# A change to a kernel

A Trainium2 kernel in raw Bass. Each change is traced through the code before it is run; then its result is given, and at the end why.

## The inputs

From the reference program:

~~~python
kernel_name = 'mk_flamingo_gated_d2_seqx_r4_423b48'
~~~

The reference program's inputs, by name, type and shape:

~~~text
x: float32 [8, 256, 512]
ctx_2048: float32 [8, 256, 512]
mask_BxS2_bk0: bool [8, 256]
g_xattn: float32 [2]
g_ffn: float32 [2]
L0_xattn_ssm_kernel: float32 [32, 512]
L0_xattn_D: float32 [32]
L0_ffn_w1: float32 [1408, 512]
L0_ffn_w2: float32 [1408, 512]
L0_ffn_w3: float32 [512, 1408]
L1_ffn_w1: float32 [2048, 512]
L1_ffn_w2: float32 [2048, 512]
L1_ffn_w3: float32 [512, 2048]
~~~

## The kernel

This version passes the check below. Parts that the changes do not touch are left out, as marked.

~~~python
from contextlib import ExitStack
import concourse.bass as bass
from concourse import mybir
ALU = mybir.AluOpType
ACT = mybir.ActivationFunctionType
F32 = mybir.dt.float32
BF16 = mybir.dt.bfloat16
FP16 = mybir.dt.float16
U8 = mybir.dt.uint8
AX = mybir.AxisListType
P = 128
MAGIC = 1.5 * 2.0 ** 23
# ... lines 13 to 17 left out
GSIZE = 64
def flamingo_two_layers(nc, x, ctx_in, mask, g_xattn, g_ffn, ssm, dskip, a_w1, a_w2, a_w3, b_w1, b_w2, b_w3, out):
    B, C, L = x.shape
    H = ssm.shape[0]
    E = C // H
    LB = L // P
    HALVES = C // P
    NT = B * HALVES
    FA = a_w1.shape[0]
    FB = b_w1.shape[0]
    JA, JB = FA // P, FB // P
# ... lines 29 to 35 left out
    with ExitStack() as ctx:
# ... lines 37 to 46 left out
        magic = sb("magic", [P, 2])
# ... lines 48 to 102 left out
        b_wT = [view(S0, [LB, FB], FP16), view(S0 + LB * FB // 2, [LB, FB], FP16),
# ... lines 104 to 108 left out
        fa_h = [view(o + s * FA, [FA]) for s in range(2)]
        o += 2 * FA
        fa_t = [view(o + s * FA, [FA]) for s in range(2)]
# ... lines 112 to 114 left out
        fa_s = [view(o + s * 512, [512]) for s in range(2)]
# ... lines 116 to 120 left out
        fa_qT = [view(o + s * L // 2, [LB, P], BF16) for s in range(2)]
# ... lines 122 to 124 left out
        fa_ti = [view(o + s * FA // 2, [FA], BF16) for s in range(2)]
        o += FA
        sm = view(o, [2, 16])
# ... lines 128 to 156 left out
        NGX, NGH = L // GSIZE, FB // GSIZE
        o = S1
        fb_h = [view(o + s * FB, [FB]) for s in range(2)]
        o += 2 * FB
        fb_t = [view(o + s * FB, [FB]) for s in range(2)]
        o += 2 * FB
        fb_hT = [view(o + s * FB, [2, JB, P], FP16) for s in range(2)]
# ... lines 164 to 166 left out
        fb_sm = view(o, [2, 16])
# ... lines 168 to 170 left out
        fb_gh = [view(o + s * 4 * NGH, [4, NGH]) for s in range(2)]
# ... lines 172 to 187 left out
        psum = ctx.enter_context(nc.psum_tensor("psum", [P, 8, 512], F32))
        def bank(i):
            return psum[:, i, :]
# ... lines 191 to 227 left out
        def wait_apart(eng, s, value):
            eng.wait_ge(s, value)
            eng.sem_inc(s_pass, 1)
# ... lines 231 to 261 left out
        with nc.Block() as block:
# ... lines 263 to 274 left out
            def _(pool):
# ... lines 276 to 278 left out
                nc.gpsimd.memset(magic[:, 0:1], MAGIC).then_inc(s_const, 1)
                nc.gpsimd.memset(magic[:, 1:2], -MAGIC).then_inc(s_const, 1)
# ... lines 281 to 345 left out
            def _(dve):
# ... lines 347 to 358 left out
                def normed(i, first):
                    for k in range(4):
                        if not first:
                            dve.wait_ge(s_xtp, i * 4 + (k - 3))
                        nc.vector.tensor_scalar(backwards(xh_l[k]),
                                                x_sb[:, i * 4 + k, :].rearrange("p (l c) -> p l c", c=P),
                                                mv[:, i * 4 + k, 0:1], rstd[:, bass.ds(i * 4 + k, 1)],
                                                ALU.subtract, ALU.mult).then_inc(s_xh, 1)
# ... lines 367 to 399 left out
        with nc.Block() as block:
            @block.sync
            def _(sp):
# ... lines 403 to 412 left out
                sp.wait_ge(s_abs, 3 * JA)
                rounds(sp, JA, values)
            @block.gpsimd
            def _(pool):
                def pairs(n, k, first):
                    if not first:
                        pool.wait_ge(s_y, n * (G * LB) - G * LB)
                    for d in range(E):
                        w = E - d
                        last = nc.gpsimd.tensor_tensor(
                            kv[k][:, :, :, PAIR0[d]:PAIR0[d] + w],
                            ctxT[:, :, bass.ds(n * GB, GB), 0:w],
                            ctxT[:, :, bass.ds(n * GB, GB), d:E], ALU.mult)
# ... lines 426 to 428 left out
            def _(pe):
                def conv(n, k, at):
# ... lines 431 to 433 left out
                    for h in range(G):
                        for lo in range(LB):
                            if not (first and k == 0 and h == 0):
                                pe.wait_ge(s_yc, n * (G * LB) + (h * LB + lo + 1 - LB))
                            for li in range(lo + 1):
                                last = nc.tensor.matmul(
                                    bank(lo)[:, 0:B * NPAIR], toep[k][:, h, (LB - 1 - lo + li) * P:(LB - lo + li) * P],
# ... lines 441 to 452 left out
                    if at == SUMS:
                        pe.wait_ge(s_red, 3)
                        nc.tensor.matmul(bank(4)[:, 0:3], ones[:, :], tot[:, 0:3], start=True, stop=True
# ... lines 456 to 458 left out
            def _(act):
# ... lines 460 to 467 left out
                def round_unit(n, w, at):
                    j = n - B0
                    act.wait_ge(s_w[w], (j + 1 + (JA + 1) // 2) * 16)
                    nc.scalar.activation(w_in[w], w_in[w], ACT.Identity, bias=magic[:, 0:1], scale=a_inv[:, w:w + 1]
# ... lines 472 to 475 left out
                    nc.scalar.activation(w_tern[w], w_in[w], ACT.Sign, bias=magic[:, 1:2]).then_inc(s_sgn, 1)
# ... lines 477 to 480 left out
                def copies(n, k, at):
                    units = sum_units(at)
                    for h in range(G):
                        for lo in range(LB):
# ... lines 485 to 488 left out
                            nc.scalar.activation(y_sb[k][:, lo, h * B:(h + 1) * B, :].rearrange("p b c -> p (b c)"),
                                                 bank(lo)[:, 0:B * NPAIR], ACT.Copy).then_inc(s_yc, 1)
# ... lines 491 to 498 left out
                    if at == SUMS - 1:
                        act.wait_ge(s_abs, 3 * JA)
                        for w in range(3):
                            nc.scalar.activation(w_in[5][:, 0, 0:JA], a_abs[:, w, :], ACT.Copy,
# ... lines 503 to 519 left out
            def _(dve):
                def contract(n, k, at):
                    if at == SUMS:
                        dve.wait_ge(s_tot, 1)
                        nc.vector.tensor_scalar(a_mean[:, 0:3], bank(4)[:, 0:3], 1.0 / (FA * L), TINY,
                                                ALU.mult, ALU.max).then_inc(s_mean, 1)
                        dve.wait_ge(s_mean, 1)
                        nc.vector.reciprocal(a_inv[:, 0:3], a_mean[:, 0:3]).then_inc(s_inv, 1)
                        nc.vector.tensor_scalar(a_fac[:, 0:3], a_mean[:, 0:3], 1.0 / QMAX, None, ALU.mult
                                                ).then_inc(s_fac, 1)
                        dve.wait_ge(s_fac, 1)
                        nc.vector.tensor_tensor(a_fac[:, 2:3], a_fac[:, 2:3], gates[:, 2:3], ALU.mult
# ... lines 532 to 536 left out
                    for d in range(E):
# ... lines 538 to 540 left out
                        last = nc.vector.tensor_tensor(prod[:, :, :, lo:lo + (E + 1) * (w - 1) + 1:E + 1],
                                                       y_d, q[:, :, :, 0:w], ALU.mult)
                        if d:
                            last = nc.vector.tensor_tensor(prod[:, :, :, d:d + (E + 1) * (w - 1) + 1:E + 1],
                                                           y_d, q[:, :, :, d:E], ALU.mult)
                    last.then_inc(s_prod, 1)
                    wait_apart(dve, s_prod, n + 1)
                    nc.vector.tensor_reduce(q, prod[:, :, :, :].rearrange("p l c (j i) -> p l (c j) i", i=E),
# ... lines 549 to 555 stand in the diff
        s_rt = sem("result_transposed")
        s_r0 = sem("residual0_done")
        f_s0 = sem("x_stats_steps")
        f_rs0 = sem("x_rstd")
        f_x = sem("a_x_steps")
# ... lines 561 to 568 left out
        f_si = sem("a_silu_done")
        f_h = sem("a_h_done")
        f_t = sem("a_h_rounded")
        f_ti = sem("a_h_integers")
        f_ht = sem("a_h_transposed")
# ... lines 574 to 581 left out
        NCH = len(NCA)
        NGA = len(GA)
        with nc.Block() as block:
            @block.gpsimd
            def _(pool):
                def root(n, k):
# ... lines 588 to 601 stand in the diff
                    wait_apart(pool, f_q, n + 1)
                    nc.gpsimd.tensor_scalar(fa_qi[k], fa_q[k], MAGIC, None, ALU.subtract).then_inc(f_qi, 1)
# ... lines 604 to 612 stand in the diff
                rstd_pow(pool, f_ve, f_rs)
            @block.tensor
            def _(pe):
                def turn_x(n, k):
                    pe.wait_ge(f_qi, n + 1)
                    if not isinstance(n, int) or n >= 1:
                        pe.wait_ge(f_qe, n)
                    for c in range(LB):
                        last = nc.tensor.transpose(bank8(0, BF16)[:, c, :], fa_qi[k][:, c * P:c * P + P],
                                                   ident_bf[:, :])
                    last.then_inc(f_qt, 1)
                def turn_hidden(n, k, g, first):
                    g0, w = GA[g]
                    pe.wait_ge(f_ti, n * NGA + (g + 1))
                    if not (first and g == 0):
                        pe.wait_ge(f_he, n * NGA + g)
                    for c in range(w):
                        last = nc.tensor.transpose(bank8(1, BF16)[:, c, :], fa_ti[k][:, (g0 + c) * P:(g0 + c + 1) * P],
                                                   ident_bf[:, :])
                    last.then_inc(f_ht, 1)
                def down(n, k, first):
                    if not first:
                        pe.wait_ge(f_r, n)
                    for g, (g0, w) in enumerate(GA):
                        pe.wait_ge(f_he, n * NGA + (g + 1))
                        for c in range(g0, g0 + w):
                            last = nc.tensor.matmul(bank(6), fa_hT[k][:, c, :], a_wT[2][:, c, :],
                                                    start=(c == 0), stop=(c == JA - 1))
                    last.then_inc(f_dn, 1)
                def chunk(n, k, c, skip_free):
                    c0, w = NCA[c]
                    if not (skip_free and c < 2):
                        pe.wait_ge(f_h, n * NCH + (c - 1))
                    for part in range(2):
                        for kk in range(LB):
                            last = nc.tensor.matmul(bank(2 + 2 * (c % 2) + part)[:, 0:w], fa_qT[k][:, kk, :],
                                                    a_wT[part][:, kk, c0:c0 + w],
                                                    start=(kk == 0), stop=(kk == LB - 1))
                    last.then_inc(f_up, 1)
                def turn_result(n, k, first):
                    pe.wait_ge(s_rp, n + 1)
                    if not first:
                        pe.wait_ge(s_r0, n)
# ... lines 656 to 658 left out
                def step(n, k, at):
                    if 0 <= at < NT:
                        pe.wait_ge(f_qe, n + 1)
                    for c in range(NCH):
                        if 0 <= at < NT:
                            chunk(n, k, c, at == 0)
                        if c == 0 and at < NT - 3:
# ... lines 666 to 677 stand in the diff
                cols = qT[:, :, :, :].rearrange("p l (h b) e -> p l h b e", b=B)
                def gather(n, b, k, first):
                    if not first:
                        act.wait_ge(s_rt, n - 1)
                    nc.scalar.activation(res[k].rearrange("p l (h e) -> p l h e", e=E),
                                         cols[:, :, k * (H // 2):(k + 1) * (H // 2), b, :], ACT.Copy
                                         ).then_inc(s_rp, 1)
                def round_x(n, k, first):
                    act.wait_ge(f_x, n * 6 + 5)
                    if not first:
                        act.wait_ge(f_qi, n - 1)
                    nc.scalar.activation(fa_q[k], fa_xh[k], ACT.Identity, bias=magic[:, 0:1], scale=sm[:, k, 3:4]
                                         ).then_inc(f_q, 1)
                def silu(n, k, c, first):
                    c0, w = NCA[c]
                    act.wait_ge(f_up, n * NCH + (c + 1))
                    if not (first and c < 2):
                        act.wait_ge(f_h, n * NCH + (c - 1))
                    nc.scalar.activation(fa_s[c % 2][:, 0:w], bank(2 + 2 * (c % 2))[:, 0:w], ACT.Silu,
                                         scale=sm[:, k, 4:5]).then_inc(f_si, 1)
                def copy_h(n, k, g):
                    g0, w = GA[g]
# ... lines 700 to 727 stand in the diff
                    for k in range(2):
                        step(i * 2 + k, k, i + 2, NT // 2)
                for n in range(NT - 4, NT + 1):
                    step(n, n % 2, n // 2 + 2, n)
            @block.vector
            def _(dve):
                def add(n, k):
                    dve.wait_ge(s_rt, n + 1)
                    x_n = x_sb[:, n, :].rearrange("p (l c) -> p l c", c=P)
                    nc.vector.scalar_tensor_tensor(x_n, backwards(bank(7)), gates[:, 0:1], x_n,
                                                   ALU.mult, ALU.add).then_inc(s_r0, 1)
# ... lines 739 to 746 left out
                def norm_x(n, k, first):
                    if not first:
                        dve.wait_ge(f_q, n - 1)
                    dve.wait_ge(f_rs0, n + 1)
                    nc.vector.tensor_scalar(fa_xh[k], x_sb[:, n, :], ag0[:, k, 0:1], rs0[:, k:k + 1],
                                            ALU.subtract, ALU.mult).then_inc(f_x, 1)
                    dve.wait_ge(f_x, n * 6 + 1)
                    nc.vector.tensor_reduce(sm[:, k, 0:1], fa_xh[k], AX.X, ALU.max, apply_absolute_value=True
                                            ).then_inc(f_x, 1)
                    dve.wait_ge(f_x, n * 6 + 2)
                    nc.vector.tensor_scalar(sm[:, k, 1:2], sm[:, k, 0:1], TINY, None, ALU.max).then_inc(f_x, 1)
                    dve.wait_ge(f_x, n * 6 + 3)
# ... lines 759 to 764 stand in the diff
                    dve.wait_ge(f_qt, n + 1)
                    nc.vector.tensor_copy(fa_qT[k], bank8(0, BF16)[:, 0:LB, :]).then_inc(f_qe, 1)
                def product(n, k, c, first):
                    c0, w = NCA[c]
                    dve.wait_ge(f_si, n * NCH + (c + 1))
                    if not first and c == 0:
                        dve.wait_ge(f_t, n - 1)
                    nc.vector.scalar_tensor_tensor(fa_h[k][:, c0:c0 + w], bank(3 + 2 * (c % 2))[:, 0:w],
                                                   sm[:, k, 5:6], fa_s[c % 2][:, 0:w], ALU.mult, ALU.mult
                                                   ).then_inc(f_h, 1)
                def scales_h(n, k):
                    dve.wait_ge(f_h, n * NCH + NCH)
                    nc.vector.tensor_reduce(sm[:, k, 6:7], fa_h[k], AX.X, ALU.max, apply_absolute_value=True
                                            ).then_inc(f_hs, 1)
                    dve.wait_ge(f_hs, n * 5 + 1)
                    nc.vector.tensor_scalar(sm[:, k, 7:8], sm[:, k, 6:7], TINY, None, ALU.max).then_inc(f_hs, 1)
                    dve.wait_ge(f_hs, n * 5 + 2)
                    nc.vector.reciprocal(sm[:, k, 9:10], sm[:, k, 7:8]).then_inc(f_hs, 1)
                    dve.wait_ge(f_hs, n * 5 + 3)
                    nc.vector.tensor_scalar(sm[:, k, 8:9], sm[:, k, 9:10], QMAX, None, ALU.mult).then_inc(f_hs, 1)
                    nc.vector.tensor_scalar(sm[:, k, 10:11], sm[:, k, 7:8], a_fac[:, 2:3], None, ALU.mult
                                            ).then_inc(f_hs, 1)
                def residual(n, k):
                    dve.wait_ge(f_dn, n + 1)
                    nc.vector.scalar_tensor_tensor(x_sb[:, n, :], bank(6), sm[:, k, 10:11], x_sb[:, n, :],
                                                   ALU.mult, ALU.add).then_inc(f_r, 1)
# ... lines 791 to 793 left out
                def step(n, k, at):
                    if 0 <= at < NT:
                        product(n, k, 0, at < 2)
                    if at >= 2:
                        residual(n - 2, k)
                    if at < NT - 3:
# ... lines 800 to 820 stand in the diff
                        mean_var(dve, f_bn, NT, f_mv, f_ve)
                pipeline(dve, step, start=-3, ahead=4)
        SC = 1.0 / float(L) ** 0.5
        c_mk = sem("mask_loaded")
# ... lines 825 to 847 left out
        with nc.Block() as block:
# ... lines 849 to 875 left out
            def _(pe):
                ctx_cols = ctxT[:, :, :, :].rearrange("p l (h b) e -> p l h b e", b=B)
                def turn_x(n, k, first):
                    pe.wait_ge(c_xh, n + 1)
                    if not first:
                        pe.wait_ge(c_xe, n - 1)
                    for c in range(LB):
                        last = nc.tensor.transpose(bank4(k)[:, c, :], at_xh[k][:, c * P:c * P + P], ident[:, :])
                    last.then_inc(c_xt, 1)
                def scores(n, k, b, first):
# ... lines 886 to 888 left out
                    dst = bank(2 + k)[:, 0:C].rearrange("p (h e) -> p h e", e=E)
# ... lines 890 to 900 left out
                def readout(n, k4, first, loaded):
# ... lines 902 to 905 left out
                    for c in range(HALVES):
                        last = nc.tensor.matmul(bank(5 + k4 % 2), at_pT[k4 % 2][:, c, :], at_mem[k4 // 2][:, c, :],
# ... lines 908 to 916 left out
                def step(n, k4, b, loaded, at):
# ... lines 918 to 922 left out
                    if at < NT - 1:
                        turn_x(n + 1, 1 - k4 % 2, at + 1 < 2)
# ... lines 925 to 930 left out
                turn_x(0, 0, True)
# ... lines 932 to 939 left out
                pe.wait_ge(f_wc, 3 * JB)
                nc.tensor.matmul(bank(7)[:, 0:3], ones[:, :], tot[:, 4:7], start=True, stop=True).then_inc(t_tot, 1)
            @block.scalar
            def _(act):
                def copy_x(n, k, first):
                    act.wait_ge(c_xt, n + 1)
                    if not first:
                        act.wait_ge(c_sc, n - 1)
                    nc.scalar.activation(at_xT[k][:, :, 0:P], bank4(k), ACT.Copy).then_inc(c_xe, 1)
# ... lines 949 to 994 left out
            def _(dve):
# ... lines 996 to 998 left out
                nc.vector.tensor_scalar(at_neg, at_m01, 1.0, -NEG, ALU.subtract, ALU.mult).then_inc(c_neg, 1)
                nc.vector.tensor_reduce(valid, at_m01, AX.X, ALU.max).then_inc(c_val, 1)
                dve.wait_ge(c_val, 1)
                nc.vector.tensor_scalar(valid, valid, gates[:, 1:2], None, ALU.mult).then_inc(c_vg, 1)
                dve.wait_ge(c_vg, 1)
                dve.wait_ge(c_neg, 1)
                def norm(n, k, first):
                    if not first:
                        dve.wait_ge(c_xt, n - 1)
                    nc.vector.tensor_scalar(at_xh[k], x_sb[:, n, :], mv[:, n, 0:1], rstd[:, bass.ds(n, 1)],
                                            ALU.subtract, ALU.mult).then_inc(c_xh, 1)
                def masked(n, k4, b, first):
# ... lines 1011 to 1013 left out
                    nc.vector.scalar_tensor_tensor(at_v[k4], bank(2 + k4 % 2)[:, 0:C], SC,
                                                   at_neg[:, bass.ds(b, 1), :].rearrange("p a c -> p (a c)"),
                                                   ALU.mult, ALU.add).then_inc(c_m, 1)
# ... lines 1017 to 1019 left out
                def weight(n, k4, b):
# ... lines 1021 to 1023 left out
                    nc.vector.tensor_tensor(asm[:, 0, 12 + k4:13 + k4], asm[:, 0, 8 + k4:9 + k4],
                                            valid[:, bass.ds(b, 1)], ALU.mult).then_inc(c_ws, 1)
                def residual(n, k4):
                    dve.wait_ge(c_ws, n * 2 + 2)
                    dve.wait_ge(c_ro, n + 1)
                    nc.vector.scalar_tensor_tensor(x_sb[:, n, :], bank(5 + k4 % 2), asm[:, 0, 12 + k4:13 + k4],
                                                   x_sb[:, n, :], ALU.mult, ALU.add).then_inc(c_r, 1)
# ... lines 1031 to 1061 left out
                dve.wait_ge(f_wa, 3 * JB)
                nc.vector.tensor_reduce(tot[:, 4:7], b_abs[:, :, :], AX.X, ALU.add).then_inc(t_red, 1)
                dve.wait_ge(t_tot, 1)
                nc.vector.tensor_scalar(b_fac[:, 0:3], bank(7)[:, 0:3], 1.0 / (FB * L), 1.0 / (QMAX * USCALE),
                                        ALU.mult, ALU.mult).then_inc(t_fac, 1)
                dve.wait_ge(t_fac, 1)
                nc.vector.tensor_tensor(b_fac[:, 2:3], b_fac[:, 2:3], gates[:, 3:4], ALU.mult).then_inc(t_fac, 1)
        NCB = FB // 512
        NGB = JB // 4
        g_x = sem("g_x_steps")
        h_x = sem("g_h_steps")
# ... lines 1073 to 1081 left out
        h_q = sem("h_rounded")
        h_u = sem("h_dequantised")
# ... lines 1084 to 1086 left out
        h_e = sem("h_copied")
        g_dn = sem("g_down_done")
        g_r = sem("g_residual_done")
        g_st = [sem(f"stored{i}") for i in range(2)]
        with nc.Block() as block:
# ... lines 1092 to 1100 left out
            def _(pe):
                def turn_x(n, k):
                    pe.wait_ge(g_hi, n + 1)
                    pe.wait_ge(g_lo, n + 1)
                    if not isinstance(n, int) or n >= 1:
                        pe.wait_ge(g_xe, n)
                    for c in range(2 * LB):
                        last = nc.tensor.transpose(bank8(0, FP16)[:, c, :],
                                                   fb_qp[k][:, c // LB, (c % LB) * P:(c % LB + 1) * P], ident_h[:, :])
                    last.then_inc(g_xt, 1)
                def chunk(n, k, c, first):
                    if not (first and c < 2):
                        pe.wait_ge(g_h, n * NCB + (c - 1))
                    for w in range(2):
                        for kk in range(2 * LB):
                            last = nc.tensor.matmul(bank(2 + 2 * (c % 2) + w), fb_qT[k][:, kk % 2, kk // 2, :],
                                                    b_wT[w][:, kk // 2, c * 512:(c + 1) * 512],
                                                    start=(kk == 0), stop=(kk == 2 * LB - 1))
                    last.then_inc(g_up, 1)
                def turn_hidden(n, k, g, first):
                    pe.wait_ge(h_hi, n * NGB + (g + 1))
                    pe.wait_ge(h_lo, n * NGB + (g + 1))
                    if not (first and g < 2):
                        pe.wait_ge(h_e, n * NGB + (g - 1))
                    for part in range(2):
                        for c in range(4):
                            last = nc.tensor.transpose(bank8((1, 7)[g % 2], FP16)[:, 4 * part + c, :],
# ... lines 1128 to 1143 stand in the diff
                    for c in range(NCB):
                        if 0 <= at < NT:
# ... lines 1146 to 1156 stand in the diff
            def _(act):
                def round_x(n, k):
                    act.wait_ge(g_x, n * 10 + 10)
                    nc.scalar.activation(fb_q[k], fb_q[k], ACT.Identity, bias=magic[:, 0:1]).then_inc(g_q, 1)
# ... lines 1161 to 1165 left out
                def copy_x(n, k, first):
                    act.wait_ge(g_xt, n + 1)
                    if not first:
                        act.wait_ge(g_up, n * NCB - NCB)
                    nc.scalar.activation(fb_qT[k].rearrange("p a k c -> p (a k) c"), bank8(0, FP16), ACT.Copy
                                         ).then_inc(g_xe, 1)
                def silu(n, k, c, first):
                    act.wait_ge(g_up, n * NCB + (c + 1))
                    if not (first and c < 2):
# ... lines 1175 to 1185 stand in the diff
                                         ACT.Copy).then_inc(h_hi, 1)
                def copy_h(n, k, g, first):
                    act.wait_ge(h_t, n * NGB + (g + 1))
                    if not first and g == 0:
                        act.wait_ge(g_dn, n - 1)
                    nc.scalar.activation(fb_hT[k][:, :, 4 * g:4 * g + 4, :],
# ... lines 1192 to 1215 stand in the diff
            @block.vector
            def _(dve):
                def group_scales(src, gx, sm_k, s_steps, at):
                    nc.vector.tensor_reduce(gx[:, 0, :], src.rearrange("p (g c) -> p g c", c=GSIZE), AX.X, ALU.max,
                                            apply_absolute_value=True).then_inc(s_steps, 1)
                    dve.wait_ge(s_steps, at + 1)
                    nc.vector.tensor_scalar(gx[:, 1, :], gx[:, 0, :], TINY, None, ALU.max).then_inc(s_steps, 1)
                    dve.wait_ge(s_steps, at + 2)
                    nc.vector.reciprocal(gx[:, 2, :], gx[:, 1, :]).then_inc(s_steps, 1)
                    nc.vector.tensor_reduce(sm_k[0], gx[:, 1, :], AX.X, ALU.max).then_inc(s_steps, 1)
                    dve.wait_ge(s_steps, at + 3)
                    nc.vector.tensor_scalar(gx[:, 2, :], gx[:, 2, :], QMAX, None, ALU.mult).then_inc(s_steps, 1)
                    dve.wait_ge(s_steps, at + 4)
                    nc.vector.reciprocal(sm_k[1], sm_k[0]).then_inc(s_steps, 1)
                    dve.wait_ge(s_steps, at + 6)
                    nc.vector.tensor_scalar(gx[:, 3, :], gx[:, 1, :], sm_k[1], USCALE, ALU.mult, ALU.mult
                                            ).then_inc(s_steps, 1)
                def spread(row, groups):
                    return row.unsqueeze(2).to_broadcast([P, groups, GSIZE])
                def grouped(v):
                    return v.rearrange("p (g c) -> p g c", c=GSIZE)
                def norm_x(n, k, first):
                    nc.vector.tensor_scalar(fb_xh[k], x_sb[:, n, :], mv[:, n, 0:1], rstd[:, bass.ds(n, 1)],
                                            ALU.subtract, ALU.mult).then_inc(g_x, 1)
                    dve.wait_ge(g_x, n * 10 + 1)
                    group_scales(fb_xh[k], fb_gx[k], (fb_sm[:, k, 0:1], fb_sm[:, k, 1:2]), g_x, n * 10 + 1)
                    nc.vector.tensor_scalar(fb_sm[:, k, 2:4], b_fac[:, 0:2], fb_sm[:, k, 0:1], None, ALU.mult
                                            ).then_inc(g_x, 1)
                    if not first:
                        dve.wait_ge(g_hi, n - 1)
                        dve.wait_ge(g_lo, n - 1)
                    nc.vector.tensor_tensor(grouped(fb_q[k]), grouped(fb_xh[k]), spread(fb_gx[k][:, 2, :], NGX),
                                            ALU.mult).then_inc(g_x, 1)
                def deq_x(n, k):
                    dve.wait_ge(g_q, n + 1)
                    dve.wait_ge(g_x, n * 10 + 8)
                    nc.vector.scalar_tensor_tensor(grouped(fb_q[k]), grouped(fb_q[k]), MAGIC,
                                                   spread(fb_gx[k][:, 3, :], NGX), ALU.subtract, ALU.mult
                                                   ).then_inc(g_u, 1)
                def low_x(n, k):
                    dve.wait_ge(g_hi, n + 1)
                    nc.vector.tensor_tensor(fb_qp[k][:, 1, :], fb_q[k], fb_qp[k][:, 0, :], ALU.subtract
                                            ).then_inc(g_lo, 1)
                def product(n, k, c):
                    dve.wait_ge(g_si, n * NCB + (c + 1))
                    nc.vector.scalar_tensor_tensor(fb_h[k][:, c * 512:(c + 1) * 512], bank(3 + 2 * (c % 2)),
# ... lines 1262 to 1280 stand in the diff
                    nc.vector.tensor_tensor(fb_tp[k][:, 1, g * 512:(g + 1) * 512], fb_t[k][:, g * 512:(g + 1) * 512],
# ... lines 1282 to 1288 stand in the diff
                    if 0 <= at < NT:
# ... lines 1290 to 1309 stand in the diff
                        residual(NT - 1, (NT - 1) % 2)
                pipeline(dve, step)
_INS = ["x", "ctx_2048", "mask_BxS2_bk0", "g_xattn", "g_ffn", "L0_xattn_ssm_kernel", "L0_xattn_D",
# ... lines 1313 to 1327 left out
~~~

## The check

Each version is built for the chip and then run in the instruction-level simulator with its race detector on. The run must end, and the outputs must be finite and agree with the reference within bounds. A version can fail by a data race, a semaphore race, a deadlock, NaN or inf, wrong values, a read of memory that it has not written, or a refusal by the build. The simulator fills memory that was never written with NaN and refuses most reads of bytes that still belong to an earlier tile.

## Change 1, to the kernel above

~~~diff
--- before.py
+++ after.py
@@ -549,7 +549,7 @@
                                             AX.X, ALU.add).then_inc(s_out, 1)
                 conv_steps(dve, contract)
         NCA = [(c, min(512, FA - c)) for c in range(0, FA, 512)]
-        GA = [(c, min(4, JA - c)) for c in range(0, JA, 4)]
+        GA = [(c, min(8, JA - c)) for c in range(0, JA, 8)]
         f_ve = sem("a_var_eps")
         f_rs = sem("a_rstd")
         s_rp = sem("result_gathered")
@@ -588,14 +588,6 @@
                     pool.wait_ge(f_s0, n * 3 + 3)
                     nc.gpsimd.tensor_tensor(rs0[:, k:k + 1], ve0[:, k:k + 1], neg_half[:, 0:1], ALU.pow
                                             ).then_inc(f_rs0, 1)
-                def integers_h(n, k, g, first):
-                    g0, w = GA[g]
-                    if g == 0:
-                        if not first:
-                            pool.wait_ge(f_ht, n * NGA - NGA)
-                        wait_apart(pool, f_t, n + 1)
-                    nc.gpsimd.tensor_scalar(fa_ti[k][:, g0 * P:(g0 + w) * P], fa_t[k][:, g0 * P:(g0 + w) * P],
-                                            MAGIC, None, ALU.subtract).then_inc(f_ti, 1)
                 def integers_x(n, k, first):
                     if not first:
                         pool.wait_ge(f_qt, n - 1)
@@ -604,9 +596,6 @@
                 def step(n, k, at):
                     if at < NT - 3:
                         root(n + 3, 1 - k)
-                    if 0 <= at < NT:
-                        for g in range(NGA):
-                            integers_h(n, k, g, at < 2)
                     if -2 <= at < NT - 2:
                         integers_x(n + 2, k, at + 2 < 2)
                 pipeline(pool, step, start=-3, ahead=4)
@@ -666,12 +655,11 @@
                             turn_result(n + 3, 1 - k, at == -3)
                         if at >= 1 and c >= 1:
                             turn_hidden(n - 1, 1 - k, c - 1, at == 1)
-                    if -1 <= at < NT - 1:
-                        turn_x(n + 1, 1 - k)
+                        if c == 1 and -1 <= at < NT - 1:
+                            turn_x(n + 1, 1 - k)
                     if at >= 1:
-                        turn_hidden(n - 1, 1 - k, NGA - 1, False)
                         down(n - 1, 1 - k, at == 1)
-                assert NGA == NCH
+                assert NGA == 2 and NCH == 3
                 pipeline(pe, step, start=-3, ahead=4)
             @block.scalar
             def _(act):
@@ -700,28 +688,35 @@
                     act.wait_ge(f_ht, n * NGA + (g + 1))
                     nc.scalar.activation(fa_hT[k][:, g0:g0 + w, :], bank8(1, BF16)[:, 0:w, :], ACT.Copy
                                          ).then_inc(f_he, 1)
-                def round_h(n, k, first):
+                def round_h(n, k):
                     act.wait_ge(f_hs, n * 5 + 4)
-                    if not first:
-                        act.wait_ge(f_ti, n * NGA - NGA)
                     nc.scalar.activation(fa_t[k], fa_h[k], ACT.Identity, bias=magic[:, 0:1], scale=sm[:, k, 8:9]
                                          ).then_inc(f_t, 1)
+                def integers_h(n, k, g, first):
+                    g0, w = GA[g]
+                    act.wait_ge(f_t, n + 1)
+                    if not first:
+                        act.wait_ge(f_ht, n * NGA - NGA)
+                    nc.scalar.activation(fa_ti[k][:, g0 * P:(g0 + w) * P], fa_t[k][:, g0 * P:(g0 + w) * P],
+                                         ACT.Identity, bias=magic[:, 1:2]).then_inc(f_ti, 1)
                 def step(n, k, batch, at):
-                    if 0 <= at < NT:
-                        act.wait_ge(f_x, n * 6 + 6)
                     for c in range(NCH):
                         if 0 <= at < NT:
+                            if c == 0:
+                                act.wait_ge(f_x, n * 6 + 6)
                             silu(n, k, c, at == 0)
-                        if at >= 1 and c >= 1:
-                            copy_h(n - 1, 1 - k, c - 1)
+                        if at >= 1 and c == 1:
+                            copy_h(n - 1, 1 - k, 0)
+                    if -2 <= at < NT - 2:
+                        round_x(n + 2, k, at + 2 < 2)
                     if at >= 1:
-                        copy_h(n - 1, 1 - k, NGA - 1)
+                        copy_h(n - 1, 1 - k, 1)
                     if at < NT - 4:
                         gather(n + 4, batch, k, at + 4 < 2)
                     if 0 <= at < NT:
-                        round_h(n, k, at < 2)
-                    if -2 <= at < NT - 2:
-                        round_x(n + 2, k, at + 2 < 2)
+                        round_h(n, k)
+                        for g in range(NGA):
+                            integers_h(n, k, g, at < 2)
                 for n in range(-4, 4):
                     step(n, n % 2, n // 2 + 2, n)
                 with act.Fori(2, (NT - 4) // 2) as i:
@@ -759,6 +754,7 @@
                     nc.vector.reciprocal(sm[:, k, 2:3], sm[:, k, 1:2]).then_inc(f_x, 1)
                     dve.wait_ge(f_x, n * 6 + 4)
                     nc.vector.tensor_scalar(sm[:, k, 3:4], sm[:, k, 2:3], QMAX, None, ALU.mult).then_inc(f_x, 1)
+                def up_scales(n, k):
                     nc.vector.tensor_scalar(sm[:, k, 4:6], a_fac[:, 0:2], sm[:, k, 1:2], None, ALU.mult
                                             ).then_inc(f_x, 1)
                 def copy_x(n, k):
@@ -800,21 +796,21 @@
                         add(n + 3, 1 - k)
                     if 0 <= at < NT:
                         product(n, k, 1, at < 2)
+                    if -2 <= at < NT - 2:
+                        norm_x(n + 2, k, at + 2 < 2)
+                    if -1 <= at < NT - 1:
+                        copy_x(n + 1, 1 - k)
+                    if 0 <= at < NT:
+                        product(n, k, 2, at < 2)
+                    if 0 <= at < NT:
+                        scales_h(n, k)
+                    if -2 <= at < NT - 2:
+                        up_scales(n + 2, k)
                     if at >= 2:
                         tile_stats(n - 2)
                     if at < NT - 3:
                         sum_stats(n + 3, 1 - k)
-                    if 0 <= at < NT:
-                        for c in range(2, NCH):
-                            product(n, k, c, at < 2)
-                    if at < NT - 3:
                         sum_var(n + 3, 1 - k)
-                    if -1 <= at < NT - 1:
-                        copy_x(n + 1, 1 - k)
-                    if 0 <= at < NT:
-                        scales_h(n, k)
-                    if -2 <= at < NT - 2:
-                        norm_x(n + 2, k, at + 2 < 2)
                     if at == NT:
                         residual(NT - 1, (NT - 1) % 2)
                         tile_stats(NT - 1)
@@ -1128,16 +1124,16 @@
                                                        fb_tp[k][:, part, (4 * g + c) * P:(4 * g + c + 1) * P],
                                                        ident_h[:, :])
                     last.then_inc(h_t, 1)
-                def down(n, k, first):
-                    if not first:
+                def down(n, k, g, first):
+                    if not first and g == 0:
                         pe.wait_ge(g_r, n)
-                    for g in range(NGB):
-                        pe.wait_ge(h_e, n * NGB + (g + 1))
-                        for c in range(4 * g, 4 * g + 4):
-                            for part in range(2):
-                                last = nc.tensor.matmul(bank(6), fb_hT[k][:, part, c, :], b_wT[2][:, c, :],
-                                                        start=(c == 0 and part == 0), stop=(c == JB - 1 and part == 1))
-                    last.then_inc(g_dn, 1)
+                    pe.wait_ge(h_e, n * NGB + (g + 1))
+                    for c in range(4 * g, 4 * g + 4):
+                        for part in range(2):
+                            last = nc.tensor.matmul(bank(6), fb_hT[k][:, part, c, :], b_wT[2][:, c, :],
+                                                    start=(c == 0 and part == 0), stop=(c == JB - 1 and part == 1))
+                    if g == NGB - 1:
+                        last.then_inc(g_dn, 1)
                 def step(n, k, at):
                     if 0 <= at < NT:
                         pe.wait_ge(g_xe, n + 1)
@@ -1146,11 +1142,13 @@
                             chunk(n, k, c, at == 0)
                         if at >= 1 and c >= 1:
                             turn_hidden(n - 1, 1 - k, c - 1, at == 1)
-                    if at < NT - 1:
-                        turn_x(n + 1, 1 - k)
                     if at >= 1:
                         turn_hidden(n - 1, 1 - k, NGB - 1, at == 1)
-                        down(n - 1, 1 - k, at == 1)
+                    for g in range(NGB):
+                        if at >= 1:
+                            down(n - 1, 1 - k, g, at == 1)
+                        if g == 1 and at < NT - 1:
+                            turn_x(n + 1, 1 - k)
                 assert NCB == NGB
                 pipeline(pe, step)
             @block.scalar
@@ -1175,11 +1173,13 @@
                         act.wait_ge(g_h, n * NCB + (c - 1))
                     nc.scalar.activation(fb_s[c % 2], bank(2 + 2 * (c % 2)), ACT.Silu,
                                          scale=fb_sm[:, k, 2:3]).then_inc(g_si, 1)
-                def round_h(n, k):
-                    act.wait_ge(h_x, n * 9 + 9)
-                    nc.scalar.activation(fb_t[k], fb_t[k], ACT.Identity, bias=magic[:, 0:1]).then_inc(h_q, 1)
+                def round_h(n, k, half):
+                    act.wait_ge(h_x, n * 10 + (9 + half))
+                    cols = slice(half * FB // 2, (half + 1) * FB // 2)
+                    nc.scalar.activation(fb_t[k][:, cols], fb_t[k][:, cols], ACT.Identity, bias=magic[:, 0:1]
+                                         ).then_inc(h_q, 1)
                 def high_h(n, k, g, first):
-                    act.wait_ge(h_u, n + 1)
+                    act.wait_ge(h_u, n * 2 + (g // 2 + 1))
                     if not first:
                         act.wait_ge(h_t, n * NGB - NGB)
                     nc.scalar.activation(fb_tp[k][:, 0, g * 512:(g + 1) * 512], fb_t[k][:, g * 512:(g + 1) * 512],
@@ -1192,24 +1192,23 @@
                                          bank8((1, 7)[g % 2], FP16).rearrange("p (a k) c -> p a k c", a=2), ACT.Copy
                                          ).then_inc(h_e, 1)
                 def step(n, k, at):
-                    if 0 <= at < NT:
-                        act.wait_ge(g_x, n * 10 + 9)
-                        silu(n, k, 0, at == 0)
-                    if at < NT - 1:
-                        round_x(n + 1, 1 - k)
-                    for c in range(1, NCB):
+                    for c in range(NCB):
                         if 0 <= at < NT:
+                            if c == 0:
+                                act.wait_ge(g_x, n * 10 + 9)
                             silu(n, k, c, at == 0)
+                        if at >= 1 and c >= 1:
+                            copy_h(n - 1, 1 - k, c - 1, at - 1 < 2)
                         if c == 2 and at < NT - 1:
+                            round_x(n + 1, 1 - k)
                             high_x(n + 1, 1 - k, at + 1 < 2)
-                        if at >= 1:
-                            copy_h(n - 1, 1 - k, c - 1, at - 1 < 2)
+                    if at >= 1:
+                        copy_h(n - 1, 1 - k, NGB - 1, at - 1 < 2)
                     if at < NT - 1:
                         copy_x(n + 1, 1 - k, at + 1 < 2)
-                    if at >= 1:
-                        copy_h(n - 1, 1 - k, NGB - 1, at - 1 < 2)
                     if 0 <= at < NT:
-                        round_h(n, k)
+                        for half in range(2):
+                            round_h(n, k, half)
                         for g in range(NGB):
                             high_h(n, k, g, at < 2)
                 pipeline(act, step)
@@ -1262,19 +1261,21 @@
                                                    fb_sm[:, k, 3:4], fb_s[c % 2], ALU.mult, ALU.mult).then_inc(g_h, 1)
                 def scale_h(n, k, first):
                     dve.wait_ge(g_h, n * NCB + NCB)
-                    group_scales(fb_h[k], fb_gh[k], (fb_sm[:, k, 4:5], fb_sm[:, k, 5:6]), h_x, n * 9)
+                    group_scales(fb_h[k], fb_gh[k], (fb_sm[:, k, 4:5], fb_sm[:, k, 5:6]), h_x, n * 10)
                     nc.vector.tensor_scalar(fb_sm[:, k, 6:7], fb_sm[:, k, 4:5], b_fac[:, 2:3], None, ALU.mult
                                             ).then_inc(h_x, 1)
                     if not first:
                         dve.wait_ge(h_hi, n * NGB - NGB)
                         dve.wait_ge(h_lo, n * NGB - NGB)
-                    nc.vector.tensor_tensor(grouped(fb_t[k]), grouped(fb_h[k]), spread(fb_gh[k][:, 2, :], NGH),
-                                            ALU.mult).then_inc(h_x, 1)
-                def deq_h(n, k):
-                    dve.wait_ge(h_q, n + 1)
-                    dve.wait_ge(h_x, n * 9 + 7)
-                    nc.vector.scalar_tensor_tensor(grouped(fb_t[k]), grouped(fb_t[k]), MAGIC,
-                                                   spread(fb_gh[k][:, 3, :], NGH), ALU.subtract, ALU.mult
+                    for half in range(2):
+                        cols, gr = slice(half * FB // 2, (half + 1) * FB // 2), slice(half * NGH // 2, (half + 1) * NGH // 2)
+                        nc.vector.tensor_tensor(grouped(fb_t[k][:, cols]), grouped(fb_h[k][:, cols]),
+                                                spread(fb_gh[k][:, 2, gr], NGH // 2), ALU.mult).then_inc(h_x, 1)
+                def deq_h(n, k, half):
+                    dve.wait_ge(h_q, n * 2 + (half + 1))
+                    cols, gr = slice(half * FB // 2, (half + 1) * FB // 2), slice(half * NGH // 2, (half + 1) * NGH // 2)
+                    nc.vector.scalar_tensor_tensor(grouped(fb_t[k][:, cols]), grouped(fb_t[k][:, cols]), MAGIC,
+                                                   spread(fb_gh[k][:, 3, gr], NGH // 2), ALU.subtract, ALU.mult
                                                    ).then_inc(h_u, 1)
                 def low_h(n, k, g):
                     dve.wait_ge(h_hi, n * NGB + (g + 1))
@@ -1282,7 +1283,7 @@
                                             fb_tp[k][:, 0, g * 512:(g + 1) * 512], ALU.subtract).then_inc(h_lo, 1)
                 def residual(n, k):
                     dve.wait_ge(g_dn, n + 1)
-                    dve.wait_ge(h_x, n * 9 + 8)
+                    dve.wait_ge(h_x, n * 10 + 8)
                     nc.vector.scalar_tensor_tensor(x_sb[:, n, :], bank(6), fb_sm[:, k, 6:7], x_sb[:, n, :],
                                                    ALU.mult, ALU.add).then_inc(g_r, 1)
                 def step(n, k, at):
@@ -1290,20 +1291,18 @@
                         product(n, k, 0)
                     if at >= 2:
                         residual(n - 2, k)
-                    if at < NT - 1:
-                        norm_x(n + 1, 1 - k, at + 1 < 2)
-                        if at < 0:
+                    for c in range(1, NCB):
+                        if c == 2 and at < NT - 1:
+                            norm_x(n + 1, 1 - k, at + 1 < 2)
+                        if c == 3 and at < NT - 1:
                             deq_x(n + 1, 1 - k)
-                    for c in range(1, NCB):
+                            low_x(n + 1, 1 - k)
                         if 0 <= at < NT:
                             product(n, k, c)
-                        if c == 1 and 0 <= at < NT - 1:
-                            deq_x(n + 1, 1 - k)
-                        if c == 2 and at < NT - 1:
-                            low_x(n + 1, 1 - k)
                     if 0 <= at < NT:
                         scale_h(n, k, at < 2)
-                        deq_h(n, k)
+                        for half in range(2):
+                            deq_h(n, k, half)
                         for g in range(NGB):
                             low_h(n, k, g)
                     if at == NT:
~~~

### Trace

**Step 1. The diff in order.**
- `GA`: groups of 8 instead of 4. Touches `NGA`, `f_ti`, `f_ht`, `f_he` and bank 1.
- Pool: `integers_h` is removed from both its definition and its step.
- PE, block a: `turn_x` moves to c == 1, the trailing `turn_hidden` goes, and the assertion becomes `NGA == 2 and NCH == 3`.
- ACT, block a: `integers_h` arrives, `round_h` loses a wait, and `round_x` and `copy_h` move.
- DVE, block a: `up_scales` is split from `norm_x`. `norm_x(n+2)` and `copy_x(n+1)` now come before `product(n, 2)`.
- PE, block b: `down` is split by g, with `turn_x` after g == 1.
- ACT, block b: `round_h` in halves, `round_x`, `copy_h` and `copy_x` moved.
- DVE, block b: `h_x` stride goes from 9 to 10, `fb_t` is handled in halves, and `norm_x`, `deq_x` and `low_x` move.

**Step 2. Group sizes.** NCH == 3 puts FA in 1025..1536, so JA is 9..12 and GA is (0, 8), (8, JA-8). Eight transposes of 128 bf16 take 8*128*2 = 2048 bytes, exactly bank 1. Does group 1 overwrite group 0 before it is copied? `pe.wait_ge(f_he, n * NGA + g)` asks 1 for tile 0, g = 1, and 2 for tile 1, g = 0, so each write follows the previous copy.

**Step 3. `integers_h` on ACT.** The input is `fa_t` in SBUF, the bias is `magic[:, 1:2]` = -MAGIC, written in the first block, and the output is bf16 in SBUF, which is legal. It waits `f_t, n + 1` for the read. For tile 2 it waits `f_ht` >= 4, meaning all transposes of tiles 0 and 1, so `fa_ti[0]` is free. Does `round_h(2)` overwrite `fa_t[0]` while `integers_h(0)` reads it? `copy_h(1, ...)` runs earlier on ACT and waits `f_ht`, which follows `f_ti` for tile 1, itself later than tile 0. That orders it. For `fa_h`, `product` keeps `f_t, n - 1`.

**Step 4. `sm` columns.** `norm_x(n+2)` writes columns 0..3 of slot k while `product(n, 2)` still needs column 5 and `silu(n, 2)` column 4. Those are written by `up_scales(n+2)`, placed after `product(n, 2)` and `scales_h(n)`. `scales_h` waits `f_h` for all three products, and each product waits `f_si`, so both readers are finished. Counts on `f_x`: five in `norm_x`, the sixth in `up_scales`. `round_x` waits 6n+5 and `silu` 6n+6, which agree.

**Step 5. `fa_qT` and bank 0.** `copy_x(n+1)` writes `fa_qT[1-k]`, last read by the chunks of tile n-1. It waits `f_qt, n + 2`, raised by `turn_x(n+1)` after chunk (n, 1) on PE, whose matmuls complete in program order. `turn_x(n+1)` waits `f_qe, n + 1`, so bank 0 has been drained.

**Step 6. Banks 2 to 5 across tiles.** Chunk c writes `bank(2 + 2 * (c % 2) + part)`. With three chunks, chunk (0, 2) uses banks 2 and 3, and chunk (1, 0) uses banks 2 and 3 again. What holds chunk (1, 0) until chunk (0, 2) has been consumed?

Its own wait is `pe.wait_ge(f_h, n * NCH + (c - 1))` = 3 - 1 = 2, which means products (0, 0) and (0, 1). Product (0, 2), the reader of bank 3, is the third increment, so this wait does not cover it.

The other wait is `pe.wait_ge(f_qe, n + 1)` = 2, that is, `copy_x(1)`. In the old DVE step `copy_x(n+1)` stood after `for c in range(2, NCH): product(...)`, so f_qe = 2 came after product (0, 2) had read bank 3. In the new step the DVE order at n = 0 is product 0, add, product 1, `norm_x(2)`, `copy_x(1)`, product 2. Now f_qe = 2 comes before product (0, 2) is issued.

**Step 7. Any other path at the first boundary?** PE at step 0 does chunk 0, `turn_result(3)`, chunk 1, `turn_x(1)`, chunk 2. With at = 0 there is no `turn_hidden` or `down`. Chunk (0, 2) waits f_h >= 1. Step 1 then waits f_qe >= 2 and f_h >= 2 and starts chunk (1, 0) with `start=(kk == 0)` into banks 2 and 3. On the other side, `silu(0, 2)` reads bank 2 after f_up = 3 and product (0, 2) reads bank 3 after f_si = 3. Nothing on PE waits for either. The left-out lines in `turn_result` come after chunk (1, 0) in step 1, and in step 0 they precede chunk (0, 2), whose result is the one being consumed.

**Step 8. A middle boundary, n = 4 to 5.** PE now also runs `down(3)`, which waits f_he >= 8, `copy_h(3, 1)`. On ACT that stands after `silu(4, 2)` and `round_x(6)`, so bank 2 is covered. `round_x(6)` waits f_x >= 41, the last of `norm_x(6)`, still before product (4, 2) on DVE. `down(3)` also waits f_r >= 3, `residual(2)`, early in DVE step 4. Chunk (5, 0) asks f_h >= 14, while product (4, 2) is number 15. Bank 3 stays unordered. The last boundary, tile NT-2 to NT-1, is the same. The Trainium skill's page on PSUM says a TensorE write and a VectorE read on one bank and quadrant at once raise a collision, and the bits or data are not arbitrated.

**Step 9. Does ACT have the same hole with `fa_s[0]`?** `silu(1, 0)` comes after `round_h(0)`, which waits f_hs >= 4, raised after product (0, 2). No hole there.

**Step 10. Cycles in block a.** `copy_x(n+1)` needs `turn_x(n+1)`, which needs chunk 1 and `integers_x(n+1)` from Pool's step n-1. `norm_x(n+2)` needs `root(n+2)` from the same earlier step. `copy_h(n-1, 1)` needs `norm_x(n+2)`, which needs product (n, 1), itself fed by chunk 1. No cycle appears.

**Step 11. Block b.** `h_x` per tile: seven in `group_scales`, one, then two halves, giving 10; ACT waits 9 and 10. `h_q` and `h_u` step by 2 per tile, and `g // 2 + 1` fits four groups. Banks 2 to 5: four chunks (c == 3 and the halves imply four) make chunk (n+1, 0) reuse the banks of chunk (n, 2), and g_h >= 4n+3 covers product (n, 2). `turn_x(n+1)` waits g_xe for bank 0. `deq_x(n+1)` at c == 3 needs `round_x` after `silu(n, 2)`, already reachable. Block b holds.

**Step 12. Weighing.** One fault stands: moving `copy_x(n+1)` ahead of `product(n, 2)` took away the only order between the reader of bank 3 and chunk (n+1, 0), and at tile 0 also the order on bank 2. The values may even survive by timing, but a race detector should report the unordered PSUM accesses first, around the tile 0 to tile 1 boundary of block a. The forecast is a data race.

Verdict before the run: it fails with a data race (chance of passing: 5 in 100).

### Result

The version failed with a data race.

~~~text
PsumBankConflict: PSUM bank conflict (core 0): PE WRITE(psum) and the earlier Activation READ(psum) both use PSUM bank 2, partitions 0-31, and nothing orders them: the earlier instruction is Activation instruction #318 and engine PE is only synchronized with Activation instructions through #317.
Prior Instruction I-2803 : ACT Activation wait:S[a_h_done]>=1 out=[dt.float32@phase_space_set+24704:[[35648, 128], [1, 384]]] in=[dt.float32@psum_set+1024:[[4096, 128], [1, 384]], 0, dt.float32@phase_space_set+30212:[[35648, 128], [1, 1]], 0] func=ActivationFunctionType.Silu  update:S[a_silu_done]++1
Current Instruction I-2117 :  PE Matmult wait:S[a_h_done]>=2 out=[dt.float32@psum_set+1024:[[4096, 128], [1, 512]]] in=[dt.bfloat16@phase_space_set:[[71296, 128], [1, 512]], dt.bfloat16@phase_space_set+56064:[[71296, 128], [1, 128]]] start_tensor_calc=True stop_tensor_calc=False tile_size=(128, 128) tile_position=(0, 0) 
~~~

## Trying a fix

Steps 6 and 7 found this fault: I-2117, `chunk` (1, 0) after `S[a_h_done]>=2`, overwrites bank 2, which `silu` (0, 2), I-2803, reads. A repair can make chunk 0 wait for `n * NCH`; the other chunks' counts already suffice, as does block b's even cycle.

~~~diff
--- before.py
+++ after.py
@@ -632,5 +632,5 @@
                     c0, w = NCA[c]
                     if not (skip_free and c < 2):
-                        pe.wait_ge(f_h, n * NCH + (c - 1))
+                        pe.wait_ge(f_h, n * NCH + max(c - 1, 0))
                     for part in range(2):
                         for kk in range(LB):
~~~

Chunk (n, 0) now follows product (n-1, 2), which reads bank 3 and itself waited for the `silu` reading bank 2, so both banks are free. That product needs only chunk (n-1, 2) and `turn_x(n)`, both earlier on PE, so no cycle arises. The counts of chunks 1 and 2 are unchanged. The remaining risk is a fault hidden behind this early stop, in left-out lines or in block b's reordering; none shows in the printed lines. Chance of passing: 88 in 100.

The patched version passed the check.

The run confirms that the lifted wait clears the report and hides no later failure; the patched version was not run on a chip. It cures the fault: `n * NCH` includes product (n-1, 2), and only an unsafe early start of chunk 0 goes. The forecast's "needs only" is false: that product also follows `add` and `norm_x(n + 1)`, which waits for Pool's `f_rs0`. `silu` has the same count, but `round_h` covers `fa_s[0]`.

## Why change 1 failed

What protected these lines before the change was `pe.wait_ge(f_qe, n + 1)`: `copy_x(n + 1, 1 - k)` stood after the product of chunk 2, which itself waits for that chunk's Silu. The rule is in both the message and the Trainium skill's PSUM page: a write and a read by two engines in one bank and quadrant must be ordered. That page reports an error and wrong data when they overlap, so a run on a chip can end with that error and wrong values (not run).

The trace in hindsight. The trace's forecast was right, and by the real cause. Step 6 decided it, and step 7 also placed silu(0, 2) on bank 2, the pair the message names.

Step 3 is false where it says "For tile 2 it waits `f_ht` >= 4, meaning all transposes of tiles 0 and 1". `n * NGA - NGA` gives 2*2 - 2 = 2, the two groups of tile 0, which is still enough for `fa_ti[0]`.

The message confirms bank 2 at the first boundary. The bank 3 race of steps 6 to 8 follows from the code but is not named by it; the patched version orders both banks with one wait. The 384 columns give FA = 1408 and JA = 11, inside step 2's range.

To carry over. When a copy or wait is moved earlier in a pipelined step, check which buffer reuse its semaphore was also ordering, especially at the tile boundary where an odd chunk count makes the last and first chunks share a `c % 2` bank.
